# A change to a kernel

A Trainium2 kernel in Tile for eight cores. Each change is traced through the code before it is run; then its result is given, and at the end why.

## The inputs

From the reference program:

~~~python
kernel_name = 'mk_metaformer_d1_conv_nchw512_r4_e4b340'
~~~

The reference program's inputs, by name, type and shape, before any split over the cores:

~~~text
x: bfloat16 [16, 128, 32, 32]
L0_conv_Wq: bfloat16 [8, 128, 16]
L0_conv_Wk: bfloat16 [8, 128, 16]
L0_conv_Wv: bfloat16 [8, 128, 16]
L0_conv_Wproj: bfloat16 [128, 128]
L0_conv_bproj: bfloat16 [128]
L0_ffn_w_gating: bfloat16 [128, 16]
L0_ffn_w1: bfloat16 [16, 128, 512]
L0_ffn_w2: bfloat16 [16, 512, 128]
~~~

## The kernel

This version passes the check below.

~~~python
import numpy as np
import concourse.bass as bass
from concourse import mybir
F32 = mybir.dt.float32
BF = mybir.dt.bfloat16
U32 = mybir.dt.uint32
ALU = mybir.AluOpType
ACTF = mybir.ActivationFunctionType
AX = mybir.AxisListType
def input_shard_spec():
    return {"x": (("core_a", "core_b", "hbm"), None, None, None)}
def _consts():
    import ml_dtypes
    k = np.arange(128)
    ident = np.eye(128)
    upper = (k[:, None] < k[None, :]).astype(np.float32)
    ones = np.ones((128, 128))
    sel = (k[:, None] == 32 * (k[None, :] // 32) + 16).astype(np.float32)
    iota = np.tile(np.arange(256)[None, :], (128, 1))
    cb = np.concatenate([ident, upper, ones, sel, iota], axis=1).astype(ml_dtypes.bfloat16)
    ebase = np.tile(128.0 * np.arange(16)[None, :], (128, 1))
    kb = (k % 32 == 16).astype(np.float32)[:, None]
    mhalf = np.full((128, 8), -0.5)
    cf = np.concatenate([ebase, kb, mhalf], axis=1).astype(np.float32)
    return cb, cf
def kernel(tc, ins, outs):
    nc = tc.nc
    out = outs[0]
    x = ins["x"]
    cbn, cfn = _consts()
    cb_d = nc.inline_tensor(cbn, name="cbn")
    cf_d = nc.inline_tensor(cfn, name="cfn")
    from contextlib import ExitStack
    with ExitStack() as es:
        cp = es.enter_context(tc.sbuf_pool(name="const", bufs=1))
        bp = es.enter_context(tc.sbuf_pool(name="batch", bufs=2))
        pp = es.enter_context(tc.sbuf_pool(name="pexp", bufs=6))
        wp = es.enter_context(tc.sbuf_pool(name="work", bufs=2))
        dp = es.enter_context(tc.tile_pool(name="dram", bufs=1, space=bass.MemoryType.DRAM))
        psS = es.enter_context(tc.psum_pool(name="psS", bufs=3))
        psO = es.enter_context(tc.psum_pool(name="psO", bufs=1))
        psM = es.enter_context(tc.psum_pool(name="psM", bufs=1))
        X = [bp.tile([128, 1024], BF, name="X") for _ in range(2)]
        cb = cp.tile([128, 768], BF, name="cb")
        cf = cp.tile([128, 25], F32, name="cf")
        wst = cp.tile([128, 3, 8, 16], BF, name="wst")
        wqk = cp.tile([128, 2, 8, 32], BF, name="wqk")
        wpr = cp.tile([128, 2, 128], BF, name="wpr")
        wgb = cp.tile([128, 16], BF, name="wgb")
        w1 = cp.tile([128, 16, 512], BF, name="w1")
        w2 = cp.tile([128, 16, 4, 128], BF, name="w2")
        wgf = cp.tile([128, 16], F32, name="wgf")
        wgc = cp.tile([128, 16], F32, name="wgc")
        nc.gpsimd.memset(wqk[:], 0.0)
        nc.gpsimd.memset(wpr[:], 0.0)
        for hh in range(2):
            nc.sync.dma_start(out=X[0][:, hh * 512:(hh + 1) * 512], in_=x[0].rearrange("c h w -> c (h w)")[:, hh * 512:(hh + 1) * 512])
        nc.scalar.dma_start(out=cb[:], in_=cb_d[:])
        for i, n in enumerate(("L0_conv_Wq", "L0_conv_Wk", "L0_conv_Wv")):
            (nc.scalar, nc.sync, nc.sync)[i].dma_start(out=wst[:, i], in_=ins[n].rearrange("h c d -> c h d"))
        nc.scalar.dma_start(out=cf[:], in_=cf_d[:])
        nc.sync.dma_start(out=X[1][:], in_=x[1].rearrange("c h w -> c (h w)"))
        nc.sync.dma_start(out=wgb[:], in_=ins["L0_ffn_w_gating"][:, :])
        for hg in range(2):
            for h in range(4):
                r = (hg * 4 + h) * 16
                nc.sync.dma_start(out=wpr[32 * h:32 * h + 16, hg, :], in_=ins["L0_conv_Wproj"][r:r + 16, :])
        nc.sync.dma_start(out=wpr[16:17, 0, :], in_=ins["L0_conv_bproj"][None, :])
        ident, upper, ones, sel, iota = (cb[:, 0:128], cb[:, 128:256], cb[:, 256:384], cb[:, 384:512], cb[:, 512:768])
        ebase, kb, mhalf = cf[:, 0:16], cf[:, 16:17], cf[:, 17:25]
        nc.gpsimd.tensor_copy(wqk[:, :, :, 0:16], wst[:, 0:2])
        nc.gpsimd.tensor_copy(wgf[:], wgb[:])
        nc.scalar.preload_act_table_set("natural_log_exp_and_others")
        def late_loads(after):
            for hh in range(2):
                d = nc.sync.dma_start(out=w1[:, hh * 8:hh * 8 + 8], in_=ins["L0_ffn_w1"][hh * 8:hh * 8 + 8].rearrange("e d h -> d e h"))
                tc.add_manual_dep(d.ins, after.ins.name, mybir.DependencyInfo(mybir.DependencyClass.Sync, mybir.DependencyReason.DATA), reason="late")
            for hh in range(2):
                d = nc.sync.dma_start(out=w2[:, hh * 8:hh * 8 + 8], in_=ins["L0_ffn_w2"][hh * 8:hh * 8 + 8].rearrange("e (p t) d -> p e t d", t=4))
                tc.add_manual_dep(d.ins, after.ins.name, mybir.DependencyInfo(mybir.DependencyClass.Sync, mybir.DependencyReason.DATA), reason="late")
        vaug = []
        for b in range(2):
            va = bp.tile([128, 8, 8, 32], BF, name="vaug")
            (nc.vector if b == 0 else nc.gpsimd).memset(va[:, :, :, 16:32], 1.0)
            vaug.append(va)
        wide = [True]
        used = [False]
        unit = [False]
        psM_last = [None]
        WARM = 256
        def warm(t, n):
            while n > 0:
                nc.tensor.matmul(t[:, 0:min(n, 512)], lhsT=ident, rhs=cb[:, 0:min(n, 512)], start=True, stop=True)
                n -= 512
        def mtile(shape, dt):
            n = 1
            for v in shape[1:]:
                n *= v
            if wide[0]:
                t = psS.tile([128, 2048 if dt == BF else 1024], dt, name="s")
            else:
                t = psM.tile([128, 1024 if dt == BF else 512], dt, name="m")
                used[0] = True
                unit[0] = True
                psM_last[0] = t
                if dt != BF:
                    warm(t, WARM)
            ap = t[:, 0:n]
            if len(shape) == 3:
                ap = ap.rearrange("p (a b) -> p a b", a=shape[1])
            elif len(shape) == 4:
                ap = ap.rearrange("p (a b c) -> p a b c", a=shape[1], b=shape[2])
            return ap
        qT, kT, XT = [None, None], [None, None], [None, None]
        def rstd_of(mv, n, eps, name, use_act):
            ve = wp.tile([128, n], F32, name=name + "_ve")
            nc.vector.tensor_scalar(out=ve[:], in0=mv, scalar1=eps, scalar2=None, op0=ALU.add)
            rs = wp.tile([128, n], F32, name=name + "_rs")
            if use_act:
                nc.scalar.activation(out=rs[:], in_=ve[:], func=ACTF.Ln)
                nc.scalar.activation(out=rs[:], in_=rs[:], func=ACTF.Exp, scale=-0.5)
            else:
                nc.gpsimd.tensor_tensor(out=rs[:], in0=ve[:], in1=mhalf[:, 0:n], op=ALU.pow)
            return rs
        def prologue(b):
            XT[b] = bp.tile([128, 8, 128], BF, name="XT")
            qT[b] = bp.tile([128, 2, 1024], BF, name="qT")
            kT[b] = bp.tile([128, 2, 1024], BF, name="kT")
            w = wide[0]
            nj = 8
            for j0 in range(0, 8, nj):
                tp = mtile([128, nj * 128], BF)
                for j in range(nj):
                    nc.tensor.transpose(tp[:, j * 128:(j + 1) * 128], X[b][:, (j0 + j) * 128:(j0 + j + 1) * 128], ident)
                nc.vector.tensor_copy(XT[b][:, j0:j0 + nj].rearrange("p j c -> p (j c)"), tp)
                yield 0.7, 0
            st = wp.tile([128, 8, 6], F32, name="st")
            mv = wp.tile([128, 8, 2], F32, name="mv")
            for j in range(8):
                nc.vector.bn_stats(out=st[:, j, :], in_=XT[b][:, j, :])
                nc.vector.bn_aggr(out=mv[:, j, :], in_=st[:, j, :])
                yield 0.35, 0
            rs = rstd_of(mv[:, :, 1], 8, 1e-6, "p", b == 0)
            yield 0.1, 0 if w else 3
            xs = bp.tile([128, 8, 128], BF, name="xs")
            for j in range(8):
                nc.vector.tensor_scalar(out=xs[:, j, :], in0=XT[b][:, j, :], scalar1=mv[:, j, 0:1], scalar2=rs[:, j:j + 1], op0=ALU.subtract, op1=ALU.mult)
                yield 0.15, 2 if j == 7 else 0
            xsf = xs[:].rearrange("p j c -> p (j c)")
            cw = 1024 if w else 512
            for hg in range(2):
                for which in range(2):
                    for c in range(0, 1024, cw):
                        ps = mtile([128, cw], F32)
                        for c2 in range(0, cw, 512):
                            n = min(512, cw)
                            nc.tensor.matmul(ps[:, c2:c2 + n], lhsT=wqk[:, which, hg * 4:hg * 4 + 4, :].rearrange("p h d -> p (h d)"), rhs=xsf[:, c + c2:c + c2 + n], start=True, stop=True)
                        if which == 0:
                            nc.vector.tensor_scalar(out=qT[b][:, hg, c:c + cw], in0=ps, scalar1=0.25, scalar2=None, op0=ALU.mult)
                        elif w:
                            nc.scalar.activation(out=kT[b][:, hg, c:c + cw], in_=ps, func=ACTF.Identity, bias=kb)
                        else:
                            nc.vector.tensor_scalar(out=kT[b][:, hg, c:c + cw], in0=ps, scalar1=kb, scalar2=None, op0=ALU.add)
                        yield 0.7, 0
            nv = 4
            for jj in range(0, 8, nv):
                ps = mtile([128, nv, 128], F32)
                for j in range(nv):
                    nc.tensor.matmul(ps[:, j], lhsT=xs[:, jj + j, :], rhs=wst[:, 2].rearrange("p h d -> p (h d)"), start=True, stop=True)
                nc.vector.tensor_copy(vaug[b][:, jj:jj + nv, :, 0:16], ps.rearrange("p j (h d) -> p j h d", h=8))
                yield 0.65, 0
        On = {}
        x1T, x1c, tn, lg, mv2, rs2 = {}, {}, {}, {}, {}, {}
        def norm_o(b, tcn, hg, osb):
            o = wp.tile([128, 512], BF, name="On%d" % hg)
            On[b, tcn, hg] = o
            if wide[0]:
                den = mtile([128, 512], F32)
                nc.tensor.matmul(den, lhsT=sel, rhs=osb[:], start=True, stop=True)
                rc = wp.tile([128, 512], F32, name="rc", bufs=1)
                nc.scalar.activation(out=rc[:], in_=den, func=ACTF.Ln)
                nc.scalar.activation(out=rc[:], in_=rc[:], func=ACTF.Exp, scale=-1.0)
                nc.vector.tensor_tensor(out=o[:], in0=osb[:], in1=rc[:], op=ALU.mult)
                yield 0.65, 0
                return
            dt_ = mtile([128, 4, 4], F32)
            for j in range(4):
                nc.tensor.matmul(dt_[:, j, :], lhsT=osb[:, j * 128:(j + 1) * 128], rhs=sel.rearrange("p (h r) -> p h r", h=4)[:, :, 0], start=True, stop=True)
            rs_ = wp.tile([128, 16], F32, name="rcs")
            nc.vector.reciprocal(rs_[:], dt_.rearrange("p j h -> p (j h)"))
            rx = wp.tile([128, 16, 32], BF, name="rcx")
            nc.gpsimd.tensor_copy(rx[:], rs_[:].unsqueeze(2).to_broadcast([128, 16, 32]))
            yield 0.2, 3
            den = mtile([128, 512], F32)
            for j in range(4):
                nc.tensor.matmul(den[:, j * 128:(j + 1) * 128], lhsT=rx[:, 4 * j:4 * j + 4, :].rearrange("p h r -> p (h r)"), rhs=ident, start=True, stop=True)
            nc.vector.tensor_tensor(out=o[:], in0=osb[:], in1=den, op=ALU.mult)
            yield 0.65, 1
        def post(b, tcn):
            if tcn == 0:
                x1T[b] = bp.tile([128, 8, 128], F32, name="x1T")
                x1c[b] = bp.tile([128, 1024], F32, name="x1c")
                tn[b] = bp.tile([128, 8, 128], BF, name="tn")
                lg[b] = bp.tile([128, 8, 16], F32, name="lg")
                mv2[b] = bp.tile([128, 8, 2], F32, name="mv2")
                rs2[b] = bp.tile([128, 8], F32, name="rs2")
            o = [On[b, tcn, 0], On[b, tcn, 1]]
            j0 = tcn * 4
            nj = 4
            for ja in range(0, 4, nj):
                pa = mtile([128, nj * 128], F32)
                for hg in range(2):
                    nc.tensor.matmul(pa, lhsT=wpr[:, hg, :], rhs=o[hg][:, ja * 128:(ja + nj) * 128], start=(hg == 0), stop=(hg == 1))
                nc.vector.tensor_tensor(out=x1T[b][:, j0 + ja:j0 + ja + nj, :].rearrange("p j c -> p (j c)"), in0=pa, in1=XT[b][:, j0 + ja:j0 + ja + nj, :].rearrange("p j c -> p (j c)"), op=ALU.add)
                yield 0.7, 0
            for ja in range(0, 4, nj):
                pb = mtile([128, nj, 128], F32)
                for j in range(nj):
                    for hg in range(2):
                        nc.tensor.matmul(pb[:, j, :], lhsT=o[hg][:, (ja + j) * 128:(ja + j + 1) * 128], rhs=wpr[:, hg, :], start=(hg == 0), stop=(hg == 1))
                nc.vector.tensor_tensor(out=x1c[b][:, (j0 + ja) * 128:(j0 + ja + nj) * 128], in0=pb.rearrange("p j c -> p (j c)"), in1=X[b][:, (j0 + ja) * 128:(j0 + ja + nj) * 128], op=ALU.add)
                yield 0.7, 0
            st = wp.tile([128, 4, 6], F32, name="st2")
            for j in range(4):
                nc.vector.bn_stats(out=st[:, j, :], in_=x1T[b][:, j0 + j, :])
                nc.vector.bn_aggr(out=mv2[b][:, j0 + j, :], in_=st[:, j, :])
                yield 0.35, 0
            rs = rstd_of(mv2[b][:, j0:j0 + 4, 1], 4, 1e-5, "q", wide[0])
            nc.gpsimd.tensor_copy(rs2[b][:, j0:j0 + 4], rs[:])
            pl = mtile([128, 4, 16], F32)
            for j in range(4):
                nc.tensor.matmul(pl[:, j, :], lhsT=x1c[b][:, (j0 + j) * 128:(j0 + j + 1) * 128], rhs=wgc[:], start=True, stop=True)
            nc.vector.tensor_copy(lg[b][:, j0:j0 + 4, :], pl)
            yield 0.7, 1
            for j in range(j0, j0 + 4):
                nc.vector.tensor_scalar(out=tn[b][:, j, :], in0=x1T[b][:, j, :], scalar1=mv2[b][:, j, 0:1], scalar2=rs[:, j - j0:j - j0 + 1], op0=ALU.subtract, op1=ALU.mult)
                yield 0.2, 0
        def bc(ap, shape):
            return ap.unsqueeze(len(shape) - 1).to_broadcast(shape)
        sync_data = mybir.DependencyInfo(mybir.DependencyClass.Sync, mybir.DependencyReason.DATA)
        ixs, xrs, fin, ntot = {}, {}, {}, {}
        def gate(u):
            b, j0 = u // 2, (u % 2) * 4
            S3 = [128, 4, 16]
            S4 = [128, 4, 2, 16]
            v, g = nc.vector, nc.gpsimd
            l2 = lg[b][:, j0:j0 + 4, :]
            rs = rs2[b][:, j0:j0 + 4]
            m1 = wp.tile([128, 4], F32, name="m1")
            v.tensor_reduce(out=m1[:], in_=l2, axis=AX.X, op=ALU.max)
            d = wp.tile(S3, F32, name="gd")
            v.tensor_tensor(out=d[:], in0=l2, in1=bc(m1[:], S3), op=ALU.subtract)
            mk = wp.tile(S4, BF, name="mk")
            v.tensor_scalar(out=mk[:, :, 0, :], in0=d[:], scalar1=0.0, scalar2=None, op0=ALU.is_ge)
            d2 = wp.tile(S3, F32, name="gd2")
            v.scalar_tensor_tensor(out=d2[:], in0=mk[:, :, 0, :], scalar=-1e30, in1=d[:], op0=ALU.mult, op1=ALU.add)
            yield 0.6, 0
            m2 = wp.tile([128, 4], F32, name="m2")
            v.tensor_reduce(out=m2[:], in_=d2[:], axis=AX.X, op=ALU.max)
            v.tensor_tensor(out=mk[:, :, 1, :], in0=d2[:], in1=bc(m2[:], S3), op=ALU.is_ge)
            dr = wp.tile(S3, F32, name="gdr")
            g.tensor_tensor(out=dr[:], in0=d[:], in1=bc(rs, S3), op=ALU.mult)
            m2r = wp.tile([128, 4], F32, name="m2r")
            g.tensor_tensor(out=m2r[:], in0=m2[:], in1=rs, op=ALU.mult)
            yield 0.3, 1
            ee = wp.tile(S3, F32, name="gee")
            nc.scalar.activation(out=ee[:], in_=dr[:], func=ACTF.Exp)
            e2 = wp.tile([128, 4], F32, name="e2")
            nc.scalar.activation(out=e2[:], in_=m2r[:], func=ACTF.Exp)
            pos = mtile([128, 5, 32], F32)
            v8 = mk[:].rearrange("p j k e -> p j (k e)")
            nc.tensor.matmul(pos[:, 0:4, :], lhsT=upper, rhs=v8, start=True, stop=False, skip_group_check=True)
            for j in range(4):
                nc.tensor.matmul(pos[:, j + 1:5, :], lhsT=ones, rhs=v8[:, j, :].unsqueeze(1).to_broadcast([128, 4 - j, 32]), start=False, stop=(j == 3), skip_group_check=True)
            pv = wp.tile([128, 5, 2, 16], F32, name="pv")
            v.tensor_copy(pv[:].rearrange("p j k e -> p j (k e)"), pos)
            yield 0.3, 1
            nt = cp.tile([128, 16], F32, name="nt%d" % u)
            ntot[u] = nt
            g.tensor_tensor(out=nt[:], in0=pv[:, 4, 0, :], in1=pv[:, 4, 1, :], op=ALU.add)
            q = wp.tile(S4, F32, name="ixa")
            v.tensor_tensor(out=q[:, :, 1, :], in0=pv[:, 0:4, 1, :], in1=pv[:, 4, 0, :].unsqueeze(1).to_broadcast(S3), op=ALU.add)
            v.tensor_copy(q[:, :, 0, :], pv[:, 0:4, 0, :])
            qo = wp.tile(S4, F32, name="ixb")
            v.tensor_scalar(out=qo[:], in0=q[:], scalar1=127.5, scalar2=1e6, op0=ALU.is_ge, op1=ALU.mult)
            v.tensor_tensor(out=q[:], in0=q[:], in1=qo[:], op=ALU.add)
            v.tensor_tensor(out=q[:], in0=q[:], in1=ebase.unsqueeze(1).to_broadcast([128, 8, 16]).rearrange("p (j k) e -> p j k e", k=2), op=ALU.add)
            v.tensor_tensor(out=q[:], in0=q[:], in1=mk[:], op=ALU.mult)
            yield 0.8, 0
            ixf = wp.tile([128, 4, 2], F32, name="ixf")
            v.tensor_reduce(out=ixf[:], in_=q[:], axis=AX.X, op=ALU.add)
            ix = cp.tile([128, 4, 2], U32, name="ix%d" % u)
            ixs[u] = ix
            v.tensor_scalar(out=ix[:], in0=ixf[:], scalar1=2048.0, scalar2=None, op0=ALU.min)
            z = wp.tile([128, 4], F32, name="z")
            v.tensor_reduce(out=z[:], in_=ee[:], axis=AX.X, op=ALU.add)
            dn = wp.tile([128, 4], F32, name="dn")
            v.scalar_tensor_tensor(out=dn[:], in0=z[:], scalar=1e-9, in1=e2[:], op0=ALU.mult, op1=ALU.add)
            v.tensor_scalar(out=dn[:], in0=dn[:], scalar1=1.0, scalar2=None, op0=ALU.add)
            gg = wp.tile([128, 2, 4], F32, name="gg")
            v.reciprocal(gg[:, 0, :], dn[:])
            v.tensor_tensor(out=gg[:, 1, :], in0=gg[:, 0, :], in1=e2[:], op=ALU.mult)
            yield 0.8, 0
            xi_d = xi_ds[u]
            scs = []
            for j in range(4):
                for k in range(2):
                    tg = wp.tile([128, 128], BF, name="tg", bufs=4)
                    v.tensor_scalar(out=tg[:], in0=tn[b][:, j0 + j, :], scalar1=gg[:, k, j:j + 1], scalar2=None, op0=ALU.mult)
                    dd = g.indirect_dma_start(out=xi_d[:, :], out_offset=bass.IndirectOffsetOnAxis(ap=ix[:, j, k:k + 1], axis=0), in_=tg[:], in_offset=None, bounds_check=2047, oob_is_err=False)
                    for q in scs:
                        tc.declare_no_dep(dd.ins, q.ins, reason="scatters write distinct rows")
                    scs.append(dd)
                yield 0.2, 1
            yield 0, 2
            xr = wp.tile([128, 16, 128], BF, name="xr")
            xrs[u] = xr
            for hh in range(2):
                dd = nc.sync.dma_start(out=xr[:, hh * 8:hh * 8 + 8, :], in_=xi_d[hh * 1024:hh * 1024 + 1024, :].rearrange("(e p) d -> p e d", p=128))
                for q in scs:
                    tc.add_manual_dep(dd.ins, q.ins.name, sync_data, reason="scattered rows")
            yield 0, 4
        chain = [False]
        alt = [0]
        def on_act():
            alt[0] ^= 1
            return wide[0] and (chain[0] or alt[0])
        def evac_copy(o, i):
            if on_act():
                nc.scalar.activation(out=o, in_=i, func=ACTF.Copy)
            else:
                nc.vector.tensor_copy(o, i)
        def experts(u):
            v = nc.vector
            eo_d = eo_ds[u]
            xr = xrs[u]
            xg = wp.tile([128, 16, 128], BF, name="xg")
            for eq in range(4):
                ps = mtile([128, 512], BF)
                for q in range(4):
                    nc.tensor.transpose(ps[:, q * 128:(q + 1) * 128], xr[:, 4 * eq + q, :], ident)
                evac_copy(xg[:, 4 * eq:4 * eq + 4, :].rearrange("p i c -> p (i c)"), ps)
                yield 0.4, 0
            for eq in range(4):
                hTs = []
                ne = 2 if wide[0] else 1
                for e in range(4 * eq, 4 * eq + 4, ne):
                    hT = wp.tile([128, ne, 4, 128], BF, name="hT%d" % ne, bufs=4 if ne == 1 else 3)
                    ph = mtile([128, ne * 4, 128], F32)
                    for i in range(ne):
                        hTs.append(hT[:, i])
                        for h in range(4):
                            nc.tensor.matmul(ph[:, 4 * i + h, :], lhsT=w1[:, e + i].rearrange("p (c t) -> p t c", t=4)[:, h, :], rhs=xg[:, e + i, :], start=True, stop=True)
                    hf = hT[:].rearrange("p i h c -> p (i h) c")
                    if on_act():
                        nc.scalar.activation(out=hf, in_=ph, func=ACTF.Relu)
                    else:
                        v.tensor_scalar(out=hf, in0=ph, scalar1=0.0, scalar2=None, op0=ALU.max)
                    yield 0.7, 0
                po = mtile([128, 4, 128], F32)
                for i in range(4):
                    for h in range(4):
                        nc.tensor.matmul(po[:, i, :], lhsT=hTs[i][:, h, :], rhs=w2[:, 4 * eq + i, h, :], start=(h == 0), stop=(h == 3))
                    if i < 3 and not wide[0]:
                        yield 0.3, 0, True
                eo = wp.tile([128, 4, 128], BF, name="eo")
                evac_copy(eo[:], po)
                nc.sync.dma_start(out=eo_d[eq * 512:(eq + 1) * 512, :].rearrange("(q p) d -> p q d", p=128), in_=eo[:])
                yield 0.7, 0
        def combine(u):
            b, j0 = u // 2, (u % 2) * 4
            ix = ixs[u]
            G = wp.tile([128, 4, 2, 128], BF, name="G")
            for j in range(4):
                for k in range(2):
                    nc.gpsimd.indirect_dma_start(out=G[:, j, k, :], out_offset=None, in_=eo_ds[u][:], in_offset=bass.IndirectOffsetOnAxis(ap=ix[:, j, k:k + 1], axis=0), bounds_check=2175, oob_is_err=False)
                yield 0, 2
            yield 0, 3
            fin[u] = cp.tile([128, 512], BF, name="fin%d" % u)
            pf = mtile([128, 4, 128], F32)
            for j in range(4):
                for k in range(2):
                    nc.tensor.matmul(pf[:, j, :], lhsT=G[:, j, k, :], rhs=ident, start=(k == 0), stop=(k == 1))
            nc.vector.tensor_tensor(out=fin[u][:], in0=pf.rearrange("p j c -> p (j c)"), in1=x1c[b][:, j0 * 128:(j0 + 4) * 128], op=ALU.add)
            send(u)
            yield 0.7, 0
        def exact_moe(b):
            v = nc.vector
            S3 = [128, 8, 16]
            S4 = [128, 8, 2, 16]
            fp = wp
            l2 = lg[b]
            m1 = fp.tile([128, 8], F32, name="fm1", bufs=1)
            v.tensor_reduce(out=m1[:], in_=l2[:], axis=AX.X, op=ALU.max)
            d = fp.tile(S3, F32, name="fd", bufs=1)
            v.tensor_tensor(out=d[:], in0=l2[:], in1=bc(m1[:], S3), op=ALU.subtract)
            mk = fp.tile(S4, BF, name="fmk", bufs=1)
            v.tensor_scalar(out=mk[:, :, 0, :], in0=d[:], scalar1=0.0, scalar2=None, op0=ALU.is_ge)
            d2 = fp.tile(S3, F32, name="fd2", bufs=1)
            v.scalar_tensor_tensor(out=d2[:], in0=mk[:, :, 0, :], scalar=-1e30, in1=d[:], op0=ALU.mult, op1=ALU.add)
            m2 = fp.tile([128, 8], F32, name="fm2", bufs=1)
            v.tensor_reduce(out=m2[:], in_=d2[:], axis=AX.X, op=ALU.max)
            v.tensor_tensor(out=mk[:, :, 1, :], in0=d2[:], in1=bc(m2[:], S3), op=ALU.is_ge)
            v.tensor_tensor(out=d[:], in0=d[:], in1=bc(rs2[b][:], S3), op=ALU.mult)
            v.tensor_tensor(out=m2[:], in0=m2[:], in1=rs2[b][:], op=ALU.mult)
            nc.scalar.activation(out=d[:], in_=d[:], func=ACTF.Exp)
            nc.scalar.activation(out=m2[:], in_=m2[:], func=ACTF.Exp)
            v.tensor_reduce(out=m1[:], in_=d[:], axis=AX.X, op=ALU.add)
            v.scalar_tensor_tensor(out=m1[:], in0=m1[:], scalar=1e-9, in1=m2[:], op0=ALU.mult, op1=ALU.add)
            v.tensor_scalar(out=m1[:], in0=m1[:], scalar1=1.0, scalar2=None, op0=ALU.add)
            v.reciprocal(m1[:], m1[:])
            v.tensor_tensor(out=m2[:], in0=m2[:], in1=m1[:], op=ALU.mult)
            pos = mtile([128, 9, 32], F32)
            v8 = mk[:].rearrange("p j k e -> p j (k e)")
            nc.tensor.matmul(pos[:, 0:8, :], lhsT=upper, rhs=v8, start=True, stop=False, skip_group_check=True)
            for j in range(8):
                nc.tensor.matmul(pos[:, j + 1:9, :], lhsT=ones, rhs=v8[:, j, :].unsqueeze(1).to_broadcast([128, 8 - j, 32]), start=False, stop=(j == 7), skip_group_check=True)
            pv = fp.tile([128, 9, 2, 16], F32, name="fpv", bufs=1)
            v.tensor_copy(pv[:].rearrange("p j k e -> p j (k e)"), pos)
            v.tensor_scalar(out=pv[:, 8, 0, :], in0=pv[:, 8, 0, :], scalar1=256.0, scalar2=None, op0=ALU.min)
            v.tensor_tensor(out=pv[:, 0:8, 1, :], in0=pv[:, 0:8, 1, :], in1=pv[:, 8, 0, :].unsqueeze(1).to_broadcast(S3), op=ALU.add)
            v.tensor_scalar(out=pv[:, 0:8], in0=pv[:, 0:8], scalar1=255.5, scalar2=None, op0=ALU.is_lt)
            v.tensor_tensor(out=pv[:, 0:8], in0=pv[:, 0:8], in1=mk[:], op=ALU.mult)
            v.tensor_tensor(out=d[:], in0=pv[:, 0:8, 0, :], in1=bc(m1[:], S3), op=ALU.mult)
            v.tensor_tensor(out=d2[:], in0=pv[:, 0:8, 1, :], in1=bc(m2[:], S3), op=ALU.mult)
            v.tensor_tensor(out=d[:], in0=d[:], in1=d2[:], op=ALU.add)
            tT = fp.tile([128, 1024], BF, name="ftT", bufs=1)
            tp = mtile([128, 1024], BF)
            for j in range(8):
                nc.tensor.transpose(tp[:, j * 128:(j + 1) * 128], tn[b][:, j, :], ident)
            v.tensor_copy(tT[:], tp)
            acc = x1T[b]
            v.memset(acc[:], 0.0)
            for e in range(16):
                for c in range(2):
                    hT = fp.tile([128, 4, 512], BF, name="fhT", bufs=1)
                    for h in range(0, 4, 2):
                        ph = mtile([128, 2, 512], F32)
                        for i in range(2):
                            nc.tensor.matmul(ph[:, i, :], lhsT=w1[:, e].rearrange("p (c t) -> p t c", t=4)[:, h + i, :], rhs=tT[:, c * 512:(c + 1) * 512], start=True, stop=True)
                        v.tensor_scalar(out=hT[:, h:h + 2, :], in0=ph, scalar1=0.0, scalar2=None, op0=ALU.max)
                    po = mtile([128, 4, 128], F32)
                    for j in range(4):
                        for h in range(4):
                            nc.tensor.matmul(po[:, j, :], lhsT=hT[:, h, j * 128:(j + 1) * 128], rhs=w2[:, e, h, :], start=(h == 0), stop=(h == 3))
                    for j in range(4):
                        v.scalar_tensor_tensor(out=acc[:, 4 * c + j, :], in0=po[:, j, :], scalar=d[:, 4 * c + j, e:e + 1], in1=acc[:, 4 * c + j, :], op0=ALU.mult, op1=ALU.add)
            ab = fp.tile([128, 8, 128], BF, name="ftT", bufs=1)
            v.tensor_copy(ab[:], acc[:])
            tp = mtile([128, 1024], BF)
            for j in range(8):
                nc.tensor.transpose(tp[:, j * 128:(j + 1) * 128], ab[:, j, :], ident)
            v.tensor_tensor(out=x1c[b][:], in0=tp, in1=x1c[b][:], op=ALU.add)
            for u in (2 * b, 2 * b + 1):
                v.tensor_scalar(out=ixs[u][:], in0=rs2[b][:].rearrange("p (j k) -> p j k", k=2), scalar1=0.0, scalar2=2048.0, op0=ALU.mult, op1=ALU.add)
        LIMIT = 128.5
        def flag_of(b):
            v = nc.vector
            mx = wp.tile([128, 16], F32, name="mx")
            v.tensor_tensor(out=mx[:], in0=ntot[2 * b][:], in1=ntot[2 * b + 1][:], op=ALU.max)
            m = wp.tile([128, 1], F32, name="mxr")
            v.tensor_reduce(out=m[:], in_=mx[:], axis=AX.X, op=ALU.max)
            fl = cp.tile([128, 1], U32, name="ovf%d" % b)
            v.tensor_scalar(out=fl[:], in0=m[:], scalar1=LIMIT, scalar2=None, op0=ALU.is_ge)
            return fl
        def send(u):
            b, c = u // 2, (u % 2) * 512
            every = cp.tile([128, 8, 512], BF, name="every%d" % u)
            with tc.collective(replica_groups=[list(range(8))], shared_outs=[every[:]], sems=1) as cc:
                (recv,) = cc.sems
                cc.remote_dma_broadcast_einops(every[:], fin[u][:], remote_sem=recv, repeat="R p f -> S p R f")
                cc.wait_inc(recv, 16, acquire=[every[:]])
            nc.sync.dma_start(out=out.rearrange("(r b) c h w -> b c r (h w)", b=2)[b][:, :, c:c + 512], in_=every[:])
        def guard(b):
            ovf = nc.values_load(flag_of(b)[0:1, 0:1], min_val=0, max_val=1)
            with tc.If(ovf):
                exact_moe(b)
        for _ in prologue(0):
            pass
        ws = mtile([128, 16], F32)
        zbig = pp.tile([128, 16, 128], BF, name="zbig", bufs=1)
        nc.gpsimd.memset(zbig[:], 0.0)
        xi_ds, eo_ds = {}, {}
        for u in range(4):
            eo_ds[u] = dp.tile([2176, 128], BF, name="eo%d" % u)
            nc.sync.dma_start(out=eo_ds[u][2048:2176, :], in_=zbig[:, 0, :])
            xi_ds[u] = dp.tile([2048, 128], BF, name="xi%d" % u)
            nc.sync.dma_start(out=xi_ds[u][:, :].rearrange("(q p) d -> p q d", p=128), in_=zbig[:])
        onesf = cp.tile([128, 128], F32, name="onesf")
        nc.gpsimd.memset(onesf[:], 1.0 / 128)
        nc.tensor.matmul(ws, lhsT=onesf[:], rhs=wgf[:], start=True, stop=True)
        nc.vector.tensor_tensor(out=wgc[:], in0=wgf[:], in1=ws, op=ALU.subtract)
        blocks = [(b, t, hg, s, h) for b in range(2) for t in range(2) for hg in range(2) for s in range(8) for h in range(4)]
        groups = [blocks[i:i + 2] for i in range(0, len(blocks), 2)]
        P = {}
        O = {}
        def emit_S(g):
            ps = psS.tile([128, 2, 512], F32, name="s")
            for i, (b, t, hg, s, h) in enumerate(groups[g]):
                nc.tensor.matmul(ps[:, i, :], lhsT=kT[b][32 * h:32 * h + 32, hg, s * 128:(s + 1) * 128], rhs=qT[b][32 * h:32 * h + 32, hg, t * 512:(t + 1) * 512], start=True, stop=True)
            n = len(groups[g])
            p = pp.tile([128, 2, 512], BF, name="P")
            a = nc.scalar.activation(out=p[:, 0:n, :], in_=ps[:, 0:n, :], func=ACTF.Exp)
            if g == 4:
                late_loads(a)
            P[g] = p
        def emit_AV(g):
            p = P.pop(g)
            for i, (b, t, hg, s, h) in enumerate(groups[g]):
                if s == 0 and h == 0:
                    O[b, t, hg] = psO.tile([128, 512], F32, name="o")
                o = O[b, t, hg]
                nc.tensor.matmul(o[32 * h:32 * h + 32, :], lhsT=vaug[b][:, s, hg * 4 + h, :], rhs=p[:, i, :], start=(s == 0), stop=(s == 7))
                if s == 7 and h == 3:
                    osb = wp.tile([128, 512], BF, name="osb")
                    nc.vector.tensor_copy(osb[:], O.pop((b, t, hg))[:])
                    add(norm_o(b, t, hg, osb), True)
                    if hg == 1:
                        add(post(b, t), True, lambda u=2 * b + t: [(gate(u), True, lambda: after_gate(u))])
        open_ = set()
        done_ = []
        def after_gate(u):
            if u == 3:
                guard(1)
                chain[0] = False
                release(1)
            return [(experts(u), False, lambda: after_experts(u))]
        def after_experts(u):
            if u // 2 in open_:
                return [(combine(u), False, None)]
            done_.append(u)
            return []
        def release(b):
            open_.add(b)
            for u in list(done_):
                if u // 2 == b:
                    done_.remove(u)
                    add(combine(u), False)
        gens = []
        now = [0]
        debt = [0.0]
        def add(gen, front_, then=None):
            (gens.insert(nfront(), [gen, now[0] + 1, True, then]) if front_ else gens.append([gen, now[0], False, then]))
        def nfront():
            return sum(1 for q in gens if q[2])
        def pump(budget):
            now[0] += 1
            debt[0] = max(debt[0] - budget, -budget)
            while debt[0] < 0:
                for q in ([hold[0]] if hold[0] else list(gens)):
                    blocked = q[2] and any(r[2] for r in gens[:gens.index(q)])
                    if q[1] <= now[0] and not blocked:
                        used[0] = False
                        try:
                            r = next(q[0])
                        except StopIteration:
                            gens.remove(q)
                            for x in (q[3]() if q[3] else ()):
                                add(*x)
                            break
                        c, dl = r[0], r[1]
                        hold[0] = q if len(r) > 2 else None
                        debt[0] += c
                        q[1] = now[0] + dl
                        if used[0] or hold[0]:
                            return
                        break
                else:
                    return
        hold = [None]
        add(prologue(1), False)
        ng = len(groups)
        wide[0] = False
        with tc.manual_schedule(engines={mybir.EngineType.PE}):
            emit_S(0)
            emit_S(1)
            emit_S(2)
            for g in range(0, ng, 2):
                if g > 0:
                    emit_S(g + 2) if g + 2 < ng else None
                if g + 3 < ng:
                    emit_S(g + 3)
                unit[0] = False
                pump(1.7)
                if not unit[0] and not hold[0]:
                    mtile([128, 512], F32)
                    warm(psM_last[0], 512)
                if g > 0:
                    emit_AV(g - 1)
                emit_AV(g)
                if (g // 2) % 2:
                    pump(0.9)
                else:
                    now[0] += 1
            emit_AV(ng - 1)
        wide[0] = True
        chain[0] = True
        guard(0)
        release(0)
        while gens:
            pump(0.9)
~~~

## The check

Each version is built for the chip and then run in the instruction-level simulator with its race detector on. The run must end, and the outputs must be finite and agree with the reference within bounds. A version can fail by a data race, a semaphore race, a deadlock, NaN or inf, wrong values, a read of memory that it has not written, or a refusal by the build. The simulator fills memory that was never written with NaN and refuses most reads of bytes that still belong to an earlier tile. Tile gives a tile its slot at its first write; tiles of one tag take their slots in the order in which the code first writes them, while other ready work may be reordered; a deadlock over slots is found when the kernel is built.

## Change 1, to the kernel above

~~~diff
--- before.py
+++ after.py
@@ -341,14 +341,14 @@
                     nc.tensor.transpose(ps[:, q * 128:(q + 1) * 128], xr[:, 4 * eq + q, :], ident)
                 evac_copy(xg[:, 4 * eq:4 * eq + 4, :].rearrange("p i c -> p (i c)"), ps)
                 yield 0.4, 0
-            for eq in range(4):
-                hTs = []
-                ne = 2 if wide[0] else 1
+            hTs = {}
+            ne = 2 if wide[0] else 1
+            def w1_part(eq):
                 for e in range(4 * eq, 4 * eq + 4, ne):
-                    hT = wp.tile([128, ne, 4, 128], BF, name="hT%d" % ne, bufs=4 if ne == 1 else 3)
+                    hT = wp.tile([128, ne, 4, 128], BF, name="hT%d" % ne, bufs=8 // ne)
                     ph = mtile([128, ne * 4, 128], F32)
                     for i in range(ne):
-                        hTs.append(hT[:, i])
+                        hTs[e + i] = hT[:, i]
                         for h in range(4):
                             nc.tensor.matmul(ph[:, 4 * i + h, :], lhsT=w1[:, e + i].rearrange("p (c t) -> p t c", t=4)[:, h, :], rhs=xg[:, e + i, :], start=True, stop=True)
                     hf = hT[:].rearrange("p i h c -> p (i h) c")
@@ -357,16 +357,24 @@
                     else:
                         v.tensor_scalar(out=hf, in0=ph, scalar1=0.0, scalar2=None, op0=ALU.max)
                     yield 0.7, 0
+            def w2_part(eq):
                 po = mtile([128, 4, 128], F32)
                 for i in range(4):
                     for h in range(4):
-                        nc.tensor.matmul(po[:, i, :], lhsT=hTs[i][:, h, :], rhs=w2[:, 4 * eq + i, h, :], start=(h == 0), stop=(h == 3))
+                        nc.tensor.matmul(po[:, i, :], lhsT=hTs[4 * eq + i][:, h, :], rhs=w2[:, 4 * eq + i, h, :], start=(h == 0), stop=(h == 3))
                     if i < 3 and not wide[0]:
                         yield 0.3, 0, True
                 eo = wp.tile([128, 4, 128], BF, name="eo")
                 evac_copy(eo[:], po)
                 nc.sync.dma_start(out=eo_d[eq * 512:(eq + 1) * 512, :].rearrange("(q p) d -> p q d", p=128), in_=eo[:])
                 yield 0.7, 0
+            for eq in range(5):
+                if eq < 4:
+                    if wide[0]:
+                        ne = 2
+                    yield from w1_part(eq)
+                if eq > 0:
+                    yield from w2_part(eq - 1)
         def combine(u):
             b, j0 = u // 2, (u % 2) * 4
             ix = ixs[u]
@@ -382,7 +390,10 @@
                 for k in range(2):
                     nc.tensor.matmul(pf[:, j, :], lhsT=G[:, j, k, :], rhs=ident, start=(k == 0), stop=(k == 1))
             nc.vector.tensor_tensor(out=fin[u][:], in0=pf.rearrange("p j c -> p (j c)"), in1=x1c[b][:, j0 * 128:(j0 + 4) * 128], op=ALU.add)
-            send(u)
+            store = send(u)
+            yield 0, 8
+            store()
+            yield 0, 0
             yield 0.7, 0
         def exact_moe(b):
             v = nc.vector
@@ -470,7 +481,7 @@
                 (recv,) = cc.sems
                 cc.remote_dma_broadcast_einops(every[:], fin[u][:], remote_sem=recv, repeat="R p f -> S p R f")
                 cc.wait_inc(recv, 16, acquire=[every[:]])
-            nc.sync.dma_start(out=out.rearrange("(r b) c h w -> b c r (h w)", b=2)[b][:, :, c:c + 512], in_=every[:])
+            return lambda: nc.sync.dma_start(out=out.rearrange("(r b) c h w -> b c r (h w)", b=2)[b][:, :, c:c + 512], in_=every[:])
         def guard(b):
             ovf = nc.values_load(flag_of(b)[0:1, 0:1], min_val=0, max_val=1)
             with tc.If(ovf):
@@ -514,9 +525,9 @@
                 if s == 7 and h == 3:
                     osb = wp.tile([128, 512], BF, name="osb")
                     nc.vector.tensor_copy(osb[:], O.pop((b, t, hg))[:])
-                    add(norm_o(b, t, hg, osb), True)
+                    add(norm_o(b, t, hg, osb), True, None, 2 * b + t)
                     if hg == 1:
-                        add(post(b, t), True, lambda u=2 * b + t: [(gate(u), True, lambda: after_gate(u))])
+                        add(post(b, t), True, lambda u=2 * b + t: [(gate(u), True, lambda: after_gate(u), u)], 2 * b + t)
         open_ = set()
         done_ = []
         def after_gate(u):
@@ -539,8 +550,8 @@
         gens = []
         now = [0]
         debt = [0.0]
-        def add(gen, front_, then=None):
-            (gens.insert(nfront(), [gen, now[0] + 1, True, then]) if front_ else gens.append([gen, now[0], False, then]))
+        def add(gen, front_, then=None, key=None):
+            (gens.insert(nfront(), [gen, now[0] + 1, True, then, key]) if front_ else gens.append([gen, now[0], False, then, key]))
         def nfront():
             return sum(1 for q in gens if q[2])
         def pump(budget):
@@ -548,7 +559,7 @@
             debt[0] = max(debt[0] - budget, -budget)
             while debt[0] < 0:
                 for q in ([hold[0]] if hold[0] else list(gens)):
-                    blocked = q[2] and any(r[2] for r in gens[:gens.index(q)])
+                    blocked = q[2] and any(r[2] and r[4] == q[4] for r in gens[:gens.index(q)])
                     if q[1] <= now[0] and not blocked:
                         used[0] = False
                         try:
@@ -588,7 +599,7 @@
                 if g > 0:
                     emit_AV(g - 1)
                 emit_AV(g)
-                if (g // 2) % 2:
+                if hold[0]:
                     pump(0.9)
                 else:
                     now[0] += 1
~~~

### Trace

1. The hunks, in order.
 - `experts`: the loop over `eq` becomes `w1_part(eq)` and `w2_part(eq)`. `hTs` becomes a dict keyed by expert. Tags `hT1`/`hT2` change bufs from 4 and 3 to `8 // ne`, that is 8 and 4. The driver `for eq in range(5)` runs w1 one step ahead of w2.
 - `combine` and `send`: the output store from `every%d` becomes a lambda that runs after `yield 0, 8`.
 - `emit_AV`, `add`, `pump`: front entries carry a key (the unit), and blocking applies only within one key.
 - Main loop: the second pump runs only if `hold[0]`, no longer on odd `g // 2`.

2. Closure and index check. `ne` is a local of `experts` that both nested generators read. It changes only between parts (`if wide[0]: ne = 2`), so one `w1_part` run keeps one value. Trips: eq=0 runs w1(0); eq=1 runs w1(1), w2(0); eq=4 runs only w2(3). `hTs[4 * eq + i]` for eq=0 reads keys 0..3, written by w1(0) as `hTs[e + i]`; for eq=3 it reads 12..15. Every key exists, including across a change from ne=1 to ne=2.

3. Is the hT slot count enough? Before w2(0) is issued, w1(0) and w1(1) have written eight experts: 8 tiles of `hT1` or 4 of `hT2`. w1(2) takes the slots that w2(0) frees, and w2(0) stands earlier in PE order. With 8 and 4 slots no wait points forward, so no slot cycle arises from this tag.

4. PSUM in `experts`. In narrow mode psM has one slot. `po` spans `yield 0.3, 0, True`, which sets `hold[0]`, so `pump` resumes only that generator, and the filler `mtile` is skipped by `not hold[0]`. Each `ph` is consumed before its yield. No second `m` tile is requested while `po` is still being filled.

5. Does less pumping starve `prologue(1)`? `emit_S(64)` is the first use of `qT[1]`; it is issued at g=62, iteration 31, before that pump. In iteration i the pump runs at now=2i+1.
 - i=0: transposes. i=1: five stats. i=2: three more, then the rstd step with delay to 8.
 - i=4: eight `xs` steps, delay to 11. i=5..8: projections 1 to 4.
 - `norm_o(0,0,0)` is added after the pump of i=8 (AV of group 15). It takes i=9 and i=11; i=10 and i=12..14 give projections 5 to 8.
 - i=15 and 16: the two `vaug` steps.
 `prologue(1)` is complete about i=17, well ahead of 31, so `qT[1]`, `kT[1]` and `vaug[1]` have writers first.

6. Keyed blocking. Could another unit's `norm_o` overtake `post` or `gate` and destroy its data? `norm_o(u+1)` writes the second slot of `On0`/`On1` (bufs 2); the first still serves `post(u)`. Within a unit, `norm_o` hg 0, hg 1 and `post` share key `2 * b + t`, and the gate is added only when `post` ends, with the same key `u`. So `post` still finds both `On[b, tcn, hg]`. Gate's tiles in `work` have two slots (`tg` four) and units start 32 groups apart. `after_gate(3)` calls `guard(1)`, which needs `ntot[2]`; gate(2) becomes available about 16 iterations before gate(3) and stands earlier in the list. Closed.

7. Deferred store. `every%d` has one cp tile per unit, so no slot is reused. `cc.wait_inc(recv, 16, acquire=[every[:]])` stands before the lambda's DMA, and that DMA is traced through Tile as an access to `every`. `send` passes back the lambda bound to its own b, c and `every`. `store()` runs before the generator ends, and `while gens: pump(0.9)` drains it. The store is neither lost nor reordered before the arrival.

8. Space: do the enlarged tags still fit? `hT1` is 4·128·2 = 1024 B per partition, 4 more slots: +4096. `hT2` is 2048 B, one more slot: +2048. Growth is 6144 B. Both tags occur, since early units run narrow and unit 3 runs wide. Totals in bytes per partition, unpadded:
 - const: cb 1536, cf 100, wst 768, wqk 1024, wpr 512, wgb 32, w1 16384, w2 16384, wgf+wgc 128, nt 256, ix 128, fin 4096, ovf 8, every 4·8192 = 32768, onesf 512. Sum 74636.
 - batch, per slot: X 2048, vaug 4096, XT 2048, qT 4096, kT 4096, xs 2048, x1T 4096, x1c 4096, tn 2048, lg 512, mv2 64, rs2 32 = 29280; two slots 58560.
 - pexp: P 6·2048 = 12288, zbig 4096. Sum 16384.
 - work, two-slot tags: rstd tiles 96, st/mv/st2 352, On 2048, rcs+rcx+osb 2112, gate tiles 3104, xr+xg 8192, eo 1024, G 2048, mx+mxr 68 = 19044; two slots 38088.
 - work, others: rc 2048, tg 1024, hT1 8192, hT2 8192, exact_moe (fm1 32, fd 512, fmk 512, fd2 512, fm2 32, fpv 1152, ftT 2048, fhT 4096) 8896. Sum 28352.
 Total after: 74636 + 58560 + 16384 + 38088 + 28352 = 216020. Before: 209876.

9. The limit. The Trainium skill's page on SBUF gives 224 KiB active per partition on trn2, less 16 KiB of DMA-descriptor scratch, about 208 KiB usable = 212992 B. The earlier version stands 3116 B below that, which agrees with its passing. The changed one stands 3028 B above it, and slot padding only adds.

10. Could an item be counted twice or be absent? `ftT` is counted once for its two uses. `rc` is used by the last `norm_o`, which runs wide; dropping its 2048 B would still leave the sum above. All pools enter one `ExitStack` and stay open together, so none reuses another's region. `exact_moe` is traced under `tc.If` in both guards, so its tags are always allocated. The overflow holds against these checks; the remaining doubt is the "about" in the usable size.

11. Weighing. The reordering, closures, keyed queue, thinner pumping and deferred store all close in steps 2 to 7. The pool sum is met at build time on every schedule: `bufs=8 // ne` adds 6 KiB where about 3 KiB remained. The forecast is a build refusal for lack of SBUF space.

Verdict before the run: the build refuses it (chance of passing: 24 in 100).

### Result

The version was refused by the build.

~~~text
ValueError: Not enough space for pool "work" with 65.1875 kb per partition, max_allocated=0 in MemoryType.SB. There was 61.6875 kb per partition left
Pool allocated at kernel.py:46
~~~

## Trying a fix

Steps 8 and 9 found this. Pool "work" asks for 65.1875 kb with 61.6875 kb left: 3584 B too much. `hT1` and `hT2` hold 8192 B each; the change added 6144 B. One tag with four two-expert slots serves both widths and keeps the lookahead.

~~~diff
--- before.py
+++ after.py
@@ -346,5 +346,7 @@
             def w1_part(eq):
                 for e in range(4 * eq, 4 * eq + 4, ne):
-                    hT = wp.tile([128, ne, 4, 128], BF, name="hT%d" % ne, bufs=8 // ne)
+                    if e % 2 == 0:
+                        pair = wp.tile([128, 2, 4, 128], BF, name="hT", bufs=4)
+                    hT = pair[:, e % 2:e % 2 + ne]
                     ph = mtile([128, ne * 4, 128], F32)
                     for i in range(ne):
@@ -352,5 +354,5 @@
                         for h in range(4):
                             nc.tensor.matmul(ph[:, 4 * i + h, :], lhsT=w1[:, e + i].rearrange("p (c t) -> p t c", t=4)[:, h, :], rhs=xg[:, e + i, :], start=True, stop=True)
-                    hf = hT[:].rearrange("p i h c -> p (i h) c")
+                    hf = hT.rearrange("p i h c -> p (i h) c")
                     if on_act():
                         nc.scalar.activation(out=hf, in_=ph, func=ACTF.Relu)
~~~

The pool falls by 8192 B to 57.1875 kb, which fits in 61.6875 kb. Four pairs hold the eight experts live before `w2_part`; the next pair waits only for matmuls issued earlier, and this holds across the switch to wide. The risk is a fault that the refusal hid: `experts(0)` is now still holding `po` when `guard(0)` is traced, and xr slots come free later. Chance of passing: 77 in 100.

The patched version passed the check.

The pass shows that the pools now fit; it prints no pool size, so 57.1875 kb stays arithmetic. The feared fault after the refusal did not appear in the simulator; the patched version was not run on a chip. The patch cures the fault for the check and keeps the one-step lookahead. In the narrow form a slot now comes free per pair of experts instead of per expert.

## Why change 1 failed

A pool must fit in what the other open pools leave; that rule comes from the message, the sizes from the code. All pools stay open in one `ExitStack`, so nothing is lent between them. Before the change the bufs counts 4 and 3 kept `work` within that space: it took 60608 B and 2560 B stayed free.

On a chip. The build refuses this version, so no program exists and nothing reaches a chip.

The trace in hindsight. The forecast of the trace was right. Step 8 decided it: its growth of 6144 B and its unpadded `work` sum of 38088 + 28352 = 66440 B both recount. Slots rounded up to 32 B add 312 B, which gives the 66752 B of the message exactly.

Step 9 is false in "3116 B below" and "3028 B above": by the message the figures are 2560 B and 3584 B. Padding makes 396 B of the 556 B difference (312 B in `work`, 84 B in `const`); the other 160 B mean that slightly less than 212992 B was usable, for a reason the message does not give. Step 11's "about 3 KiB remained" is likewise 2.5 KiB.

The message settles step 10's doubt about the usable size. The patched version leaves the queue, the thinner pumping and the deferred store unchanged, so its pass supports steps 5 to 7 for the simulator. Step 2 is false in saying that both nested generators read `ne`: `w1_part` does, while `w2_part` uses `hTs` and `wide[0]`. Its conclusion, that every key exists, stands. The trace named no second fault, and the run showed none.

To carry over. When a change raises `bufs`, adds a tag or enlarges a tile while SBUF is nearly full, add up every tag of every open pool, with 32 B slot padding, and count separately tags that differ only by a name suffix.
